# Final pass of the last feed-forward layer: residual add divided between the Vector engine and GpSimd, output stores adapted

A Trainium2 kernel in raw Bass, reviewed for correctness before it was run.

## The reference

~~~python
import numpy as np
import jax
import jax.numpy as jnp
def _softmax(x, axis=-1):
    return jax.nn.softmax(x, axis=axis)
def _gelu(x):
    return jax.nn.gelu(x, approximate=True)
def _silu(x):
    return jax.nn.silu(x)
def _sigmoid(x):
    return jax.nn.sigmoid(x)
def _layernorm(x, axis=-1, eps=1e-05):
    m = jnp.mean(x, axis=axis, keepdims=True)
    v = jnp.var(x, axis=axis, keepdims=True)
    return (x - m) / jnp.sqrt(v + eps)
def _scatter_add(tgt, idx, src, axis=0):
    return tgt.at[idx].add(src)
def _segment_sum(src, seg, n):
    return jax.ops.segment_sum(src, seg, n)
kernel_name = 'mk_macaron_d1_jaxref_r4_378d84'
def setup_inputs(seed: int=0):
    np.random.seed(seed)
    _w = jnp.asarray
    def _L0_attn_setup():
        import jax, jax.numpy as jnp
        import numpy as np
        import math
        B, L, D, N2 = (8, 1024, 256, 32)
        def s4d_kernel(log_dt, log_A_real, A_imag, C_real, C_imag, length):
            dt = jnp.exp(log_dt)[:, None]
            A = -jnp.exp(log_A_real) + 1j * A_imag
            dtA = A * dt
            C = (C_real + 1j * C_imag) * (jnp.exp(dtA) - 1.0) / A
            t = jnp.arange(length, dtype=jnp.float32)
            vand = jnp.exp(dtA[:, :, None] * t)
            K = 2.0 * jnp.einsum('dn,dnl->dl', C, vand).real
            return K
        key = jax.random.key(seed)
        ks = jax.random.split(key, 6)
        x = jax.random.normal(ks[0], (B, L, D), dtype=jnp.float32)
        log_dt = jax.random.uniform(ks[1], (D,), minval=math.log(0.001), maxval=math.log(0.1)).astype(jnp.float32)
        log_A_real = jnp.log(0.5 * jnp.ones((D, N2), jnp.float32))
        A_imag = math.pi * jnp.broadcast_to(jnp.arange(N2, dtype=jnp.float32), (D, N2))
        C_real = jax.random.normal(ks[2], (D, N2), dtype=jnp.float32)
        C_imag = jax.random.normal(ks[3], (D, N2), dtype=jnp.float32)
        W = jax.random.normal(ks[4], (D, D), dtype=jnp.float32) / jnp.sqrt(jnp.float32(D))
        b = jax.random.normal(ks[5], (D,), dtype=jnp.float32) * 0.01
        return dict(x=x, log_dt=log_dt, log_A_real=log_A_real, A_imag=A_imag, C_real=C_real, C_imag=C_imag, W=W, b=b)
    _L0_attn_in = _L0_attn_setup()
    def _L0_ffn_setup():
        import jax, jax.numpy as jnp
        import numpy as np
        D_IN, D_HID = (256, 1024)
        def _ternary(key, shape):
            return jax.random.randint(key, shape, -1, 2).astype(jnp.float32)
        def _tlin(x, w, s):
            return jnp.einsum('bsi,oi->bso', x, w) * s
        key = jax.random.key(seed)
        ks = jax.random.split(key, 12)
        inv = lambda fan: 1.0 / np.sqrt(fan).astype(np.float32)
        return {'x': jax.random.normal(ks[0], (4, 512, D_IN), dtype=jnp.float32), 'w1_w': _ternary(ks[1], (D_HID, D_IN)), 'w1_s': jax.random.uniform(ks[2], (D_HID,), dtype=jnp.float32) * inv(D_IN), 'w2_w': _ternary(ks[3], (D_HID, D_IN)), 'w2_s': jax.random.uniform(ks[4], (D_HID,), dtype=jnp.float32) * inv(D_IN), 'h1_w': _ternary(ks[5], (D_HID, D_HID)), 'h1_s': jax.random.uniform(ks[6], (D_HID,), dtype=jnp.float32) * inv(D_HID), 'h2_w': _ternary(ks[7], (D_HID, D_HID)), 'h2_s': jax.random.uniform(ks[8], (D_HID,), dtype=jnp.float32) * inv(D_HID), 'w3_w': _ternary(ks[9], (D_IN, D_HID)), 'w3_s': jax.random.uniform(ks[10], (D_IN,), dtype=jnp.float32) * inv(D_HID)}
    _L0_ffn_in = _L0_ffn_setup()
    _d = {'L0_attn_x': _L0_attn_in['x'], 'L0_attn_log_dt': _L0_attn_in['log_dt'], 'L0_attn_log_A_real': _L0_attn_in['log_A_real'], 'L0_attn_A_imag': _L0_attn_in['A_imag'], 'L0_attn_C_real': _L0_attn_in['C_real'], 'L0_attn_C_imag': _L0_attn_in['C_imag'], 'L0_attn_W': _L0_attn_in['W'], 'L0_attn_b': _L0_attn_in['b'], 'L0_ffn_w1_w': _L0_ffn_in['w1_w'], 'L0_ffn_w1_s': _L0_ffn_in['w1_s'], 'L0_ffn_w2_w': _L0_ffn_in['w2_w'], 'L0_ffn_w2_s': _L0_ffn_in['w2_s'], 'L0_ffn_h1_w': _L0_ffn_in['h1_w'], 'L0_ffn_h1_s': _L0_ffn_in['h1_s'], 'L0_ffn_h2_w': _L0_ffn_in['h2_w'], 'L0_ffn_h2_s': _L0_ffn_in['h2_s'], 'L0_ffn_w3_w': _L0_ffn_in['w3_w'], 'L0_ffn_w3_s': _L0_ffn_in['w3_s']}
    _x0 = _d['L0_attn_x']
    _d['L0_attn_x'] = jax.random.normal(jax.random.fold_in(jax.random.key(seed), 1), (4, 1024, 256), dtype=_x0.dtype)
    del _x0
    return _d
def reference(L0_attn_x, L0_attn_log_dt, L0_attn_log_A_real, L0_attn_A_imag, L0_attn_C_real, L0_attn_C_imag, L0_attn_W, L0_attn_b, L0_ffn_w1_w, L0_ffn_w1_s, L0_ffn_w2_w, L0_ffn_w2_s, L0_ffn_h1_w, L0_ffn_h1_s, L0_ffn_h2_w, L0_ffn_h2_s, L0_ffn_w3_w, L0_ffn_w3_s):
    def _L0_attn_ref(x, log_dt, log_A_real, A_imag, C_real, C_imag, W, b):
        import jax, jax.numpy as jnp
        import numpy as np
        import math
        B, L, D, N2 = (8, 1024, 256, 32)
        def s4d_kernel(log_dt, log_A_real, A_imag, C_real, C_imag, length):
            dt = jnp.exp(log_dt)[:, None]
            A = -jnp.exp(log_A_real) + 1j * A_imag
            dtA = A * dt
            C = (C_real + 1j * C_imag) * (jnp.exp(dtA) - 1.0) / A
            t = jnp.arange(length, dtype=jnp.float32)
            vand = jnp.exp(dtA[:, :, None] * t)
            K = 2.0 * jnp.einsum('dn,dnl->dl', C, vand).real
            return K
        Bb, Ll, Dd = x.shape
        K = s4d_kernel(log_dt, log_A_real, A_imag, C_real, C_imag, Ll)
        n_fft = 2 * Ll
        x_t = jnp.transpose(x, (0, 2, 1))
        k_f = jnp.fft.rfft(K, n=n_fft)
        x_f = jnp.fft.rfft(x_t, n=n_fft)
        y = jnp.fft.irfft(x_f * k_f[None], n=n_fft)[:, :, :Ll]
        y = jnp.transpose(y, (0, 2, 1))
        y = jax.nn.gelu(y, approximate=False)
        return y @ W.T + b
    def _L0_ffn_ref(x, w1_w, w1_s, w2_w, w2_s, h1_w, h1_s, h2_w, h2_s, w3_w, w3_s):
        import jax, jax.numpy as jnp
        import numpy as np
        D_IN, D_HID = (256, 1024)
        def _ternary(key, shape):
            return jax.random.randint(key, shape, -1, 2).astype(jnp.float32)
        def _tlin(x, w, s):
            return jnp.einsum('bsi,oi->bso', x, w) * s
        h = jax.nn.silu(_tlin(x, w1_w, w1_s)) * _tlin(x, w2_w, w2_s)
        h = jax.nn.gelu(_tlin(h, h1_w, h1_s), approximate=False)
        h = jax.nn.gelu(_tlin(h, h2_w, h2_s), approximate=False)
        return _tlin(h, w3_w, w3_s)
    x = L0_attn_x
    x = x + 0.5 * _L0_ffn_ref(_layernorm(x, axis=-1), L0_ffn_w1_w, L0_ffn_w1_s, L0_ffn_w2_w, L0_ffn_w2_s, L0_ffn_h1_w, L0_ffn_h1_s, L0_ffn_h2_w, L0_ffn_h2_s, L0_ffn_w3_w, L0_ffn_w3_s)
    x = x + _L0_attn_ref(_layernorm(x, axis=-1), L0_attn_log_dt, L0_attn_log_A_real, L0_attn_A_imag, L0_attn_C_real, L0_attn_C_imag, L0_attn_W, L0_attn_b)
    x = x + 0.5 * _L0_ffn_ref(_layernorm(x, axis=-1), L0_ffn_w1_w, L0_ffn_w1_s, L0_ffn_w2_w, L0_ffn_w2_s, L0_ffn_h1_w, L0_ffn_h1_s, L0_ffn_h2_w, L0_ffn_h2_s, L0_ffn_w3_w, L0_ffn_w3_s)
    return x
_drawn_inputs = setup_inputs
def setup_inputs(seed=0):
    import zlib
    import numpy as np
    out = dict(_drawn_inputs(seed))
    spreads = {'L0_attn_log_A_real': (-0.6931471824645996, 0.2)}
    factors = {}
    for name, (base, spread) in spreads.items():
        noise = np.random.default_rng([zlib.crc32(name.encode()), seed]).standard_normal(out[name].shape)
        drawn = base * np.exp(spread * noise) if base else spread * noise
        out[name] = jnp.asarray(drawn.astype(out[name].dtype))
    for name, factor in factors.items():
        out[name] = (out[name] * factor).astype(out[name].dtype)
    return out
~~~

## The kernel before

This version passed the check below.

Parts that the change does not touch are left out, as marked.

~~~python
import itertools
import math
from contextlib import ExitStack
import numpy as np
from concourse import mybir
P = 128
D = 256
HID = 1024
KH = HID // P
B = 4
L = 1024
NB = L // P
NT = B * NB
CH = 512
TPC = CH // P
NC = B * L // CH
PASSES = 2 * NC
NS = 32
DG = 64
F = 2 * P
EPS = 1e-5
F32 = mybir.dt.float32
F16 = mybir.dt.float16
I32 = mybir.dt.int32
ALU = mybir.AluOpType
ACT = mybir.ActivationFunctionType
AXX = mybir.AxisListType.X
E0, E1, E2 = 10, 7, 8
EQ = 12
EX, ED, EI, EY, EG, EW = 10, 12, 18, 0, 6, 10
EP, EK, EC = 12, 9, 12
POWERS = [P * j for j in range(1, NB)] + [1 << s for s in range(7)]
NP = len(POWERS)
# ... lines 34 to 37 left out
TWO_PI = 2.0 * math.pi
MAGIC = 12582912.0
PI_MAX = 3.1415925
# ... lines 41 to 44 left out
C_ID = 0
C_HALF = 130
C_POW = 138
C_SIGN = 152
C_DA = 160
C_IR = 416
C_WC = 672
C_WD = 928
C_END = 1056
FREQS = np.concatenate([np.arange(0, P, 2), np.arange(1, P, 2)])
TOKENS = np.array([P * (2 * (n % 4) + p // 64) + (p % 64 if n < 4 else P - 1 - p % 64) for n in range(NB) for p in range(P)])
# ... lines 56 to 89 left out
SLOTS = 26
H1, H2, REST = 0, 8, 16
MIXED = [("u", 0), ("u", 1), ("u", 2), ("u", 3), ("d", 0), ("u", 4), ("u", 5), ("d", 1), ("u", 6), ("u", 7)]
UPS = [REST + n for n, (what, _) in enumerate(MIXED) if what == "u"]
DOWNS = [REST + n for n, (what, _) in enumerate(MIXED) if what == "d"]
MIXED_GATES = [sum(what == "u" for what, _ in MIXED[:n + 1]) - 1 for n in range(len(MIXED))]
USES = [(what, m, l) for what, m in MIXED for l in range(2 if what == "u" else 1)]
EARLY = 3
WEIGHT_PIECES = 11
P_WH, P_W3 = 2, 10
STAGES = 4
POOL_CASTS = (1, 3, 5, 7, 9)
ACT_CASTS = (0, 2, 4, 6, 8, 10)
def T(i, s):
    return KH + SLOTS * i + s
CAST_AT = {2: 3, 4: 8, 6: 12, 8: 14, 10: 15}
AGAIN = {13: ((0, 1), (2, 3, 4, 5)), 14: ((6,), (7, 8, 9, 10))}
AGAIN_FROM = T(13, 4)
AGAIN_BESIDE = [650] * 6 + [0] * 3 + [650] * 15 + [0, 0]
TERNARY = range(6, 10)
CUBES_FROM = T(3, 12)
CUBES_BESIDE = [2600] * 16 + [800] * 4 + [2000, 800, 800, 2000, 800, 800]
SIN_AT = 28
PROJECTION_AT = 17
FIRST = 5
# ... lines 115 to 120 left out
TAPS_HIGH_AT, TAPS_LOW_AT = T(3, 9), T(3, 11)
SPECTRUM_AT = T(3, 13), T(3, 15), T(3, 22), T(3, 24)
SPECTRUM_COPY_AT = T(3, 14), T(3, 20), T(3, 23), T(3, 25)
SPECTRUM_OUT_AT = T(3, 25), T(3, 25), T(4, 2), T(4, 3)
XN_AT, XFOLD_AT, XHIGH_AT, XLOW_AT, XDFT_AT, XOUT_AT = (9, 10), 11, 12, 14, (16, 16, 17, 18), (17, 17, 18, 20)
PRODUCTS_AT, SUM_AT, YHIGH_AT, YLOW_AT, INVERSE_AT = 25, (12, 13), 14, 15, (18, 19)
YODD_AT, JOIN_AT, GELU_AT, GLOW_AT = (19, 20), (20, 20), (21, 23), 25
PROJECT_AT, RESIDUAL_AT = (0, 1, 2, 3), (1, 2, 3, 4)
BIAS_AT = 19
SUMS_AT, SCALES_AT = ((19, None), (3, 4)), 6
BESIDE = [0, 500, 2000, 2700, 2700, 2700, 2000, 6800] + [0, 500, 2000, 2700, 2700, 2700, 1000, 0]
BESIDE += [200, 200, 200, 2700, 2700, 200, 200, 1300, 200, 7300]
PAIRED = [1200, 2700, 3500, 3500, 3500, 3500] + BESIDE[6:25] + [2500]
TAPS_BESIDE = BESIDE[:14] + [2000, 0, 0, 0, 0, 0, 1300, 0, 0, 0, 0, 3000]
ROUNDS = (range(0, 3), range(3, 4))
RC = 16
FACTORS_HIGH_AT, FACTORS_LOW_AT = T(1, 20), T(1, 23)
SPREAD_AT = ((T(2, 2), T(2, 6), T(2, 11), T(2, 13), T(2, 20), T(2, 23)), (T(2, 8), T(2, 9)))
HALF_AT = ((T(2, 4), T(2, 9), T(2, 14), T(2, 19), T(3, 4), T(3, 6)), (T(2, 11), T(2, 15)))
MIX = ((0, 0), (0, 1), (1, 0))
FAST = 13
QD, HF = KH // 2, CH // 2
ROWS = [m + QD * r for m in range(QD) for r in range(2)]
G12, G11, G22, G21, T1, T3, T2, T4 = range(8)
U1, U3, U2 = T1, T3, T2
WIDE = 7 * HF
OPERAND = {1: G11, 2: G21, 3: G22, 4: T4, 5: T1, 6: T2, 7: T3}
T_PARTS = ((G11, T1), (T1, T2), (T2, T4 + 1))
PART_OF = {g: n for n, (lo, hi) in enumerate(T_PARTS) for g in range(lo, hi)}
PSUM_TILES = {"keep": None, "first": (2, 6), "middle": (5, 7), "last": (3, 4)}
SUMS_OF_WEIGHTS_AT = {T(12, 15): 0, T(13, 0): 1, T(13, 1): 2, T(13, 2): 3}
# ... lines 152 to 162 left out
N_QUAD_SPLITS = splits_before(PASSES, 1, 0, 0)
# ... lines 164 to 181 left out
N_FFN_SPLITS = 3 * KH * FAST + KH * (PASSES - FAST) + N_QUAD_SPLITS
N_SPLITS = N_FFN_SPLITS + 1 + 2 + 1 + 2 * B * 5
# ... lines 184 to 256 left out
def build_program(nc, x, w12, wh, w3, sc, s3, bias, wt, ks, cst, cst16, out):
    with ExitStack() as ctx:
        def sb(name, shape, dt=F32):
            return ctx.enter_context(nc.sbuf_tensor(name, shape, dt))
        def sem(name):
            return ctx.enter_context(nc.semaphore(name))
        wall = sb("wall", [P, 22528], F16)
        W12 = wall[:, 0:4096].rearrange("p (h l k n) -> p h l k n", h=2, l=2, k=2)
        WH = wall[:, 4096:20480].rearrange("p (l q k n) -> p l q k n", l=2, q=4, k=KH)
# ... lines 266 to 319 left out
        s_ = [small[:, 448 + 64 * i:512 + 64 * i] for i in range(9)]
        mm = cs[:, C_POW:C_POW + NP].unsqueeze(2).to_broadcast([P, NP, DG])
        zs = [arena[:, 9088:9088 + W14], arena[:, 9984:9984 + W14]]
        pb = stage[:, 4096:6144].bitcast(F16).rearrange("p (o n) -> p o n", o=4)
# ... lines 324 to 343 left out
        MAIN, WARM = 5, 14
        psf = [ctx.enter_context(nc.psum_tensor(f"psf{i}", [P, CH], F32)) for i in range(MAIN)]
        pss = [ctx.enter_context(nc.psum_tensor(f"pss{i}", [P, CH], F32)) for i in range(8 - MAIN)]
# ... lines 347 to 352 left out
        def stage_of(i):
            k = i % STAGES
            return kt.rearrange("p j d -> p (j d)") if k == 3 else stage[:, 2048 * k:2048 * (k + 1)]
        s_x = [sem(f"s_x{i}") for i in range(NC)]
        s_x0a, s_cst, s_scl, s_ks, s_s3, s_bb, s_wt, s_dft = (sem(f"s_{n}") for n in (
            "x0a", "cst", "scl", "ks", "s3", "bb", "wt", "dft"))
        s_w0 = [sem(f"s_w0{i}") for i in range(2)]
        s_st = [sem(f"s_st{i}") for i in range(STAGES)]
        s_again = [sem(f"s_again{i}") for i in range(2)]
        s_out = [sem(f"s_out{i}") for i in range(NC)]
        s_cast, s_castp, s_cast2, s_same = sem("s_cast"), sem("s_castp"), sem("s_cast2"), sem("s_same")
        s_up, s_hid, s_down = sem("s_up"), sem("s_hid"), sem("s_down")
        s_silu, s_gate, s_gelu, s_hi, s_lo = (sem(f"s_{n}") for n in ("silu", "gate", "gelu", "hi", "lo"))
        s_y, s_xup, s_sc, s_init = sem("s_y"), sem("s_xup"), sem("s_sc"), sem("s_init")
        s_ln, s_lnc, s_rs, s_rsc = sem("s_ln"), sem("s_lnc"), sem("s_rs"), sem("s_rsc")
        s_halved = sem("s_halved")
        s_nrm, s_phi, s_plo, s_t0 = sem("s_nrm"), sem("s_phi"), sem("s_plo"), sem("s_t0")
        s_tr = sem("s_tr")
        s_dve, s_pool = sem("s_dve"), sem("s_pool")
        s_ed, s_sin, s_half = sem("s_ed"), sem("s_sin"), sem("s_half")
        s_xn, s_xhi, s_yhi, s_ghi = sem("s_xn"), sem("s_xhi"), sem("s_yhi"), sem("s_ghi")
        s_pm, s_rnd, s_kt = ([sem(f"s_{n}{e}") for e in range(2)] for n in ("pm", "rnd", "kt"))
        s_spec, s_gd, s_xd, s_xf, s_inv, s_cg, s_proj = (sem(f"s_{n}") for n in (
            "spec", "gd", "xd", "xf", "inv", "cg", "proj"))
        s_yodd = sem("s_yt")
        s_c0, s_xb = sem("s_c0"), sem("s_xb")
        s_tile = {kind: sem(f"s_t{kind}") for kind in PSUM_TILES}
# ... lines 380 to 390 left out
        def bank_use(i, what, n=0):
            if what == "up":
                return 34 * i - 2 + USES.index(("u", n // 2, n % 2)) if i else n
            if what == "hid":
                return 16 + 34 * i + n
            return 34 * i + 32 + (USES.index(("d", n, 0)) if i + 1 < PASSES else n)
        def bank_free(n):
            if n < 16:
                return (s_gate if n % 2 else s_silu), n // 2 + 1
            i, s = divmod(n - 16, 34)
            if s < 16:
                return s_lo, tile(i, 1, s) + 1
            what, m, l = USES[s - 16] if i + 1 < PASSES else ("d", s - 16, 0)
            if what == "u":
                return (s_gate if l else s_silu), KH * (i + 1) + m + 1
            return s_xup, 2 * i + m + 1
        def source(p):
            i, s = divmod(p, 3 * KH)
# ... lines 409 to 414 left out
        FAST_USES, FAST_BANKS = fast_uses(bank_use(FAST, "hid") % MAIN)
        BANK_OF = dict(zip(FAST_USES, FAST_BANKS))
        def released(use):
# ... lines 418 to 422 left out
            if kind == "d":
                return s_xup, 2 * i + n + 1
            n = quad(i, n) + 1
            return {"keep": (s_kept, (n + 1) // 2), "first": (s_u1, n), "middle": (s_c22, n), "last": (s_c1221, n)}[kind]
        def fast_tile(*use):
            return fast_banks[BANK_OF[use]]
        def up_bank(i, n):
            return fast_tile("u", i, n) if i > FAST else psf[bank_use(i, "up", n) % MAIN]
        def down_bank(i, g):
            return fast_tile("d", i, g) if i >= FAST else psf[bank_use(i, "down", g) % MAIN]
        def at(a, g, n=1):
            return a[:, HF * g:HF * (g + n)]
# ... lines 435 to 438 left out
        def spread2(a):
            return a.unsqueeze(1).to_broadcast([P, 2, HF])
        def split_of(i, l, q, part=None):
            return splits_before(i, l, q, len(parts(l, q)) if part is None else part + 1)
        def words_free(i, l, q):
            if q >= 2:
# ... lines 445 to 448 left out
        def halves_to(i, l, q, part):
            lo, hi = parts(l, q)[part]
            if l == 1:
                a, z = HF * (lo - G11), HF * (hi - G11)
                return regions[q][:, a:z], regions[q][:, WIDE + a:WIDE + z], at(words[q % 2], lo, hi - lo)
            if hi - lo == 2:
                row = q + QD * (lo // 2)
                return hab[:, i % 2, row, 0, :], hab[:, i % 2, row, 1, :], at(words[q % 2], lo, 2)
            tiles = hab[:, i % 2, q:q + QD + 1:QD, :, :]
            return tiles[:, :, 0, :], tiles[:, :, 1, :], both(at(words[q % 2], 0, 4))
        def groups(i):
            return ((0, 2), (2, 1), (3, 1)) if i + 1 == PASSES else ((0, 2), (2, 2))
        def st_count(i):
            return 16 * (i // STAGES + (i % STAGES > 0))
        def cast_of(p):
            return (s_castp, POOL_CASTS.index(p) + 1) if p in POOL_CASTS else (s_cast, ACT_CASTS.index(p) + 1)
        mark, pmark = {}, {}
        def rates(ch):
            yield from ch.exp(exps, logs, *s2_)
            ch.mul(s_[4], ai, ed)
        def angles(ch):
            th, t1, t2 = (arena[:, W14 * i:W14 * (i + 1)] for i in (0, 2, 3))
            ch.mul(th.rearrange("p (m d) -> p m d", m=NP), s_[4].unsqueeze(1).to_broadcast([P, NP, DG]), mm)
            for quarter, dst in ((0.25, zs[0]), (0.0, zs[1])):
                yield
                ch.two(t1, th, 1.0 / TWO_PI, quarter, ALU.mult, ALU.add)
                ch.two(t1, t1, 1.0, MAGIC, ALU.mult, ALU.add)
# ... lines 476 to 483 left out
        def decays(ch):
            ch.fma(s_[3], ea, -1.0, ed, ALU.mult, ALU.mult)
            ch.mul(al.rearrange("p (m d) -> p m d", m=NP), s_[3].unsqueeze(1).to_broadcast([P, NP, DG]), mm)
            yield 1500
        def growth(ch):
# ... lines 489 to 581 left out
        def dve_program(e):
            w = Waits(e)
            ch = Chain(e, w, s_dve)
            now, strand_at = {"slot": 0}, {}
            def rows_of(i):
                c = i % NC
                return xr[:, TPC * c:TPC * (c + 1), :]
# ... lines 589 to 639 left out
            def sum_weights(which):
                a11, a12, a21, a22 = (WH[:, 1, 2 * r:2 * r + 2, QD * c:QD * (c + 1), :] for r in range(2) for c in range(2))
                s1, s2, s3, s4 = (t[:, :, :, :] for t in sums16)
                if which == 0:
                    w.wait_ge(s_castp, len(POOL_CASTS))
                    w.wait_ge(s_cast, len(ACT_CASTS))
                    w.wait_ge(s_dve, mark["products", 2 * B - 1][1])
                    w.wait_ge(s_c0, 2 * B)
                    e.tensor_tensor(s3, a11, a21, ALU.subtract).then_inc(s_wsum, 1)
# ... lines 649 to 672 left out
            def check_ternary():
                yield At(CUBES_FROM)
                w.wait_ge(s_rnd[1], 2 * len(ROUNDS[1]))
                for n, (p, h) in enumerate(itertools.product(TERNARY, range(2))):
                    kept16, cube = pieces[p][1][:, 1024 * h:1024 * (h + 1)], cubes[:, 1024 * h:1024 * (h + 1)]
# ... lines 678 to 722 left out
            def gate(i, m):
# ... lines 724 to 728 left out
                e.scalar_tensor_tensor(
                    out=ht[:, (KH * i + m) % 3, :], in0=up_bank(i, 2 * m + 1)[:, :], scalar=scf[:, 1, m:m + 1],
                    in1=sil[:, m % 2, :], op0=ALU.mult, op1=ALU.mult).then_inc(s_gate, 1)
            def down(i, g):
                t0, n = groups(i)[g]
                at = 2 * i + g
                rows = rows_of(i)[:, t0:t0 + n, :]
                v = down_bank(i, g)[:, 0:D * n].rearrange("p (t d) -> p t d", t=n)
                w.wait_ge(s_down, at + 1)
                w.wait_ge(s_sc, 5)
                e.tensor_tensor(v, v, s3b[:, :].unsqueeze(1).to_broadcast([P, n, D]), ALU.mult).then_inc(s_y, 1)
                w.wait_ge(s_y, at + 1)
                if i < NC:
                    w.wait_ge(s_x[i], 16)
                else:
                    w.wait_ge(s_dve, mark["x2", (i - NC) // 2][1])
                e.tensor_tensor(rows, rows, v, ALU.add).then_inc(s_xup, 1)
            def sums(i):
                c, rows = i % NC, rows_of(i)
                for t in range(TPC):
                    if i == 0:
                        w.wait_ge(s_x[0] if t >= 2 else s_x0a, 16)
                    elif i < NC:
                        w.wait_ge(s_x[c], 16)
                    else:
                        w.wait_ge(s_dve, mark["x2", c // 2][1])
                    e.bn_stats(st6[:, 0, t, :], rows[:, t, :]).then_inc(s_ln, 1)
                w.wait_ge(s_ln, 8 * i + 4)
                for t in range(TPC):
                    e.bn_aggr(mv[:, 0, t, :], st6[:, 0, t, :]).then_inc(s_ln, 1)
                return 2300
            def norm_first():
                w.wait_ge(s_rs, 2)
                for t in range(TPC):
                    e.tensor_scalar(xnp[:, t, :], rows_of(0)[:, t, :], mv[:, 0, t, 0:1], rs[:, 0, t:t + 1],
                                    ALU.subtract, ALU.mult).then_inc(s_nrm, 1)
            def low_first(k):
# ... lines 766 to 824 left out
            def conv_sums(b, part):
                rows = xr[:, NB * b:NB * (b + 1), :]
                tiles = range(TPC * part, TPC * (part + 1))
                w.wait_ge(s_xup, 4 * b + 4)
                for t in tiles:
                    e.bn_stats(st6[:, 1 + part, t % TPC, :], rows[:, t, :]).then_inc(s_lnc, 1)
# ... lines 831 to 913 left out
            def bias_rows(b):
                rows = xr[:, NB * b:NB * (b + 1), :]
                w.wait_ge(s_bb, 16)
                w.wait_ge(s_xn, 2 * NB * (b + 1))
                e.tensor_tensor(rows, rows, bb[:, :].unsqueeze(1).to_broadcast([P, NB, D]), ALU.add).then_inc(s_xb, 1)
                return 2300
            def residual(b, pair):
# ... lines 921 to 934 left out
            def fixed(i, s):
# ... lines 936 to 938 left out
                if t == KH - 1:
                    w.wait_ge(s_s3, 16)
                    e.tensor_scalar(s3b[:, :], s3b[:, :], 0.5 * 2.0 ** -E2, None, ALU.mult).then_inc(s_sc, 1)
                if t == PROJECTION_AT + 2:
                    w.wait_ge(s_half, 1)
# ... lines 944 to 997 left out
            for n, e2 in enumerate((-E0, E1 - E0, -E1, -E2)):
                e.tensor_scalar(scf[:, n, :], scr[:, n, :], 2.0 ** e2, None, ALU.mult).then_inc(s_sc, 1)
            w.wait_ge(s_sc, 4)
            for k in range(2):
                low_first(k)
# ... lines 1003 to 1009 left out
            for i in range(PASSES):
                if i >= FAST:
                    fast_layers(i)
                else:
                    for s in range(2 * KH):
                        split_low(tile(i, 1, s))
                        slot(i, s)
                if i + 1 < PASSES:
                    behind = 0
                    for n, (what, m) in enumerate(MIXED):
                        if what == "u":
                            gate(i + 1, m)
                        if i >= FAST and n == 1:
                            low_quad(i, 2, 3)
                        last = MIXED_GATES[n] - (what == "u" and m + 1 < KH)
                        while behind <= last:
                            split_low_x(i + 1, behind)
                            behind += 1
                        if what == "d":
                            down(i, m)
                        slot(i, REST + n)
                else:
                    assert strand.over and cubed.over and checked.over and mark["ternary"] < T(4, 9)
                    low_quad(i, 2, 3)
                    w.wait_ge(s_lo, N_FFN_SPLITS - N_QUAD_SPLITS)
                    w.wait_ge(s_loq, N_QUAD_SPLITS)
                    ch.after()
                    e.tensor_tensor(los[:, :], los[:, :], los[:, :], ALU.mult).then_inc(s_fl, 1)
                    w.wait_ge(s_fl, 1)
                    e.tensor_scalar(los[:, :], los[:, :], 1e30, None, ALU.is_lt).then_inc(s_fl, 1)
                    w.wait_ge(s_fl, 2)
                    e.reduce_sum(tot[:, 0:1], los[:, :], AXX).then_inc(s_fl, 1)
                    e.reduce_sum(tot[:, 1:2], bad[:, :], AXX).then_inc(s_fl, 1)
                    w.wait_ge(s_fl, 4)
                    e.tensor_tensor(tot[:, 0:1], tot[:, 0:1], tot[:, 1:2], ALU.subtract).then_inc(s_fl, 1)
                    for g in range(len(groups(i))):
                        down(i, g)
                        if g == 0:
                            w.wait_ge(s_fl, 6)
                            e.tensor_scalar(flag[:, :], fast_tile("flag", i, 0)[0:1, 0:1], float(P * N_SPLITS), None,
                                            ALU.not_equal).then_inc(s_flag, 1)
        def pool_program(e):
            w = Waits(e)
            ch = Chain(e, w, s_pool)
            now = {"slot": 0}
            def scales_of(i):
                r, n = rs[:, 0, :], 4 * i - 2
                w.wait_ge(s_ln, 8 * (i + 1))
                e.tensor_scalar(r, mv[:, 0, :, 1], EPS, 1.0, ALU.add, ALU.mult).then_inc(s_rs, 1)
                if i:
                    e.tensor_scalar(rn[:, 0, :], mv[:, 0, :, 0], -1.0, 0.0, ALU.mult, ALU.add).then_inc(s_rs, 1)
                w.wait_ge(s_rs, n + 2 if i else 1)
                w.wait_ge(s_halved, 1)
                e.tensor_tensor(r, r, half[:, :], ALU.pow).then_inc(s_rs, 1)
# ... lines 1064 to 1080 left out
            def powers():
                yield At(mark["z"][0])
                w.wait_ge(s_cast, len(ACT_CASTS))
                w.wait_ge(s_cast2, 3)
                for o in range(4):
# ... lines 1086 to 1088 left out
                yield At(mark["pj"][0])
                w.wait_ge(s_dve, mark["pj"][1])
                for n, c in enumerate(ROUNDS[0]):
                    for time in doubled(ch, 0, c):
# ... lines 1093 to 1096 left out
            def first_products(u):
                ds = slice(P * (u % 2), P * (u % 2 + 1))
                yield At(T(FIRST + u - 1, PRODUCTS_AT))
                w.wait_ge(s_xf, 4 * (u + 1))
                w.wait_ge(s_dve, mark["xlo", u][1])
                if u:
                    w.wait_ge(s_dve, mark["y", u - 1][1])
                    w.wait_ge(s_inv, 2 * u)
                ch.done(e.tensor_tensor(xf[:, 0], xf[:, 1], xf[:, 2], ALU.add))
                yield 2600
                ch.after()
                total = ch.done(e.tensor_tensor(
                    acc[:, 0], xf[:, 0], g3[:, 0, 0, ds].unsqueeze(1).to_broadcast([P, NB, P]), ALU.mult))
                yield 2600
                for j in range(1, NB):
# ... lines 1112 to 1115 left out
                    k = ch.done(e.tensor_tensor(
                        tv, xf[:, 0, 0:NB - j], g3[:, 0, j, ds].unsqueeze(1).to_broadcast([P, NB - j, P]), ALU.mult))
                    yield 300 + 2.3 * P * (NB - j)
                    ch.after(k)
                    add = e.tensor_tensor(acc[:, 0, j:NB], acc[:, 0, j:NB], tv, ALU.add)
                    if j + 1 == NB:
                        add.then_inc(s_c0, 1)
                    else:
                        total = ch.done(add)
                    yield 300 + 2.3 * P * (NB - j)
                pmark["products", u] = now["slot"], ch.n
            def beside():
                yield from powers()
                for u in range(2 * B):
                    yield from first_products(u)
            strand = Strand(beside())
            e.memset(half[:, :], -0.5).then_inc(s_halved, 1)
            scales_of(0)
            w.wait_ge(s_nrm, TPC)
            w.wait_ge(s_w0[0], 16)
            e.tensor_copy(W12[:, 0, 1, :, 0:D], first_w[:, 1, :, 0:D]).then_inc(s_cast2, 1)
            w.wait_ge(s_w0[1], 16)
            for l in range(2):
                e.tensor_copy(W12[:, 0, l, :, D:2 * D], first_w[:, l, :, D:2 * D]).then_inc(s_cast2, 1)
            cast(1)
            w.wait_ge(s_ks, 16)
            for n, _ in enumerate(rates(ch)):
                if n == 4:
# ... lines 1144 to 1151 left out
                    cast((5, 7, 9)[n])
            pmark["angles"] = 0, ch.n
            for i in range(PASSES):
                for s in range(SLOTS):
                    now["slot"] = T(i, s)
                    if 0 < i < PASSES - 1 and s == norm_slots(i)[0]:
                        scales_of(i + 1)
                    b = (i - FIRST + 1) // 2
                    if (i - FIRST) % 2 and s == SCALES_AT and 0 <= b < B:
                        conv_scales(b)
                    strand.run(now["slot"], 1700 if s in UPS else 3400)
            assert strand.over
        def act_program(e):
            w = Waits(e)
            def cast_first():
                w.wait_ge(s_w0[0], 16)
                e.activation(W12[:, 0, 0, :, 0:D], first_w[:, 0, :, 0:D], ACT.Copy).then_inc(s_cast, 1)
            def cast(p):
                w.wait_ge(s_st[p % STAGES], st_count(p))
                e.activation(pieces[p][1], stage_of(p), ACT.Copy).then_inc(s_cast, 1)
            def silu(i, m):
                n = KH * i + m
                w.wait_ge(s_sc, 4)
                w.wait_ge(s_up, 2 * n + 1)
                w.wait_ge(s_gate, n - 1)
                e.activation(sil[:, m % 2, :], up_bank(i, 2 * m)[:, :], ACT.Silu,
                             scale=scf[:, 0, m:m + 1]).then_inc(s_silu, 1)
            def split_high(p):
# ... lines 1180 to 1265 left out
            def tables():
# ... lines 1267 to 1271 left out
                yield At(FACTORS_HIGH_AT)
                w.wait_ge(s_dve, mark["pj"][1])
                for q in range(2):
                    e.activation(pb[:, 2 * q, :], pj[q].rearrange("p d h j -> p (d h j)"), ACT.Copy,
                                 scale=2.0 ** EP).then_inc(s_half, 1)
            def spread(r, n):
                c = 2 * ROUNDS[r][0] + n
                w.wait_ge(s_pool, pmark["zero"][1])
                w.wait_ge(s_dve, mark["pb"][1])
                if n > 1:
                    w.wait_ge(s_rnd[r], n - 1)
# ... lines 1283 to 1296 left out
            def taps_high():
                w.wait_ge(s_kt[0], 8 * len(ROUNDS[0]))
                w.wait_ge(s_kt[1], 8 * len(ROUNDS[1]))
                e.activation(k16[:, 0, :], kt.rearrange("p j d -> p (j d)"), ACT.Copy,
                             scale=2.0 ** EK).then_inc(s_half, 1)
# ... lines 1302 to 1306 left out
            def x_normed(u, part):
# ... lines 1308 to 1310 left out
                if not u:
                    w.wait_ge(s_spec, 8)
                    w.wait_ge(s_tern, 2 * len(TERNARY))
                dst = (arena[:, 0:512], xnb)[part]
                for t in range(TPC):
                    e.activation(dst[:, P * t:P * (t + 1)], xr[:, NB * b + TPC * part + t, P * dh:P * (dh + 1)], ACT.Identity,
                                 bias=rn[:, 1 + part, t:t + 1], scale=rs[:, 1 + part, t:t + 1]).then_inc(s_xn, 1)
            def x_high(u):
                w.wait_ge(s_dve, mark["xfold", u][1])
                w.wait_ge(s_xd, 4 * u)
                for o, rows in enumerate((slice(0, 64), slice(64, P))):
                    e.activation(x16[rows, o, :], arena[rows, 0:1024], ACT.Copy, scale=2.0 ** EX).then_inc(s_xhi, 1)
            def x_out(u, n):
                o, part = divmod(n, 2)
                w.wait_ge(s_xd, 4 * u + n + 1)
                if u:
                    w.wait_ge(s_dve, mark["products", u - 1][1])
                e.activation(xf[:, 1 + part, o::2, :],
                             pss[n % 3][:, :].rearrange("p (n d) -> p n d", n=4), ACT.Copy,
                             scale=2.0 ** -(EX + ED)).then_inc(s_xf, 1)
            def y_high(u):
                w.wait_ge(s_dve, mark["y", u][1])
                for q, flat in enumerate((yr_flat, yl_flat)):
                    e.activation(y16[q][:, 0, :], flat, ACT.Copy, scale=2.0 ** (EY - EK - EC)).then_inc(s_yhi, 1)
# ... lines 1335 to 1337 left out
            def gelu_high(u, half):
                cols = slice(D * half, D * (half + 1))
                y = pss[1 + half][:, :].rearrange("p (o n) -> p o n", o=2)
                g = g16[u % 2][:, 0, :].rearrange("p (o n) -> p o n", o=2)[:, :, cols]
                w.wait_ge(s_dve, mark["join", u, half][1])
                e.activation(y, y, ACT.Gelu, scale=2.0 ** -(EY + EI)).then_inc(s_cg, 1)
                w.wait_ge(s_cg, 2 * u + half + 1)
# ... lines 1345 to 1420 left out
        def pe_program(e):
# ... lines 1422 to 1491 left out
            def product(i, q, p, out, ks):
# ... lines 1493 to 1496 left out
                for k in ks:
                    w.wait_ge(s_loq, split_of(i, 1, k, PART_OF[g] if len(parts(1, k)) == 3 else None))
                    if p in (1, 2, 4):
                        stationary = WH[:, 1, q // 2 + 2 * (p == 4), k + QD * (p != 1), ms]
# ... lines 1501 to 1549 left out
            def fast_down(i, t, bank, half, rows, count):
                for m in rows:
# ... lines 1552 to 1556 left out
                    if m == ROWS[-1] and count:
                        ins.then_inc(s_down, 1)
            def down(i, t, bank, half, ks, count):
                w.wait_ge(*cast_of(P_W3))
                for k in ks:
# ... lines 1562 to 1566 left out
                    if k == KH - 1 and count:
                        ins.then_inc(s_down, 1)
            def rounds(r):
                marks, done = ((pmark, s_pool), (mark, s_dve))[r]
# ... lines 1571 to 1583 left out
            def spectrum(q):
                w.wait_ge(s_dft, 16)
                w.wait_ge(s_dve, mark["k16"][1])
                bank = side(q % 2, s_gd, 2 * q + 1)
                for lo, hi in ((0, 2),) if q else ((0, 1), (1, 2)):
# ... lines 1589 to 1600 left out
            def x_transform(u, n):
                o, part = divmod(n, 2)
                w.wait_ge(s_dve, mark["xlo", u][1])
                bank, moving = side(n % 3, s_xf, 4 * u + n + 1), x16[:, o, CH * (1 - part):CH * (2 - part)]
                for k, at in enumerate((P * part, 2 * P * (1 + o) + P * part)):
                    ins = e.matmul(bank[:, :], dft16[:, at:at + P], moving, start=(k == 0), stop=(k == 1))
                ins.then_inc(s_xd, 1)
            def inverse(u, half):
                w.wait_ge(s_dve, mark["ylo", u][1])
                bank = side(1 + half, s_dve, mark["glo", u, half][1])
                for n in range(4):
# ... lines 1612 to 1617 left out
            def projection(b, pair):
                w.wait_ge(s_dve, mark["w"][1])
                w.wait_ge(s_dve, mark["glo", 2 * b + 1, 1][1])
                bank = side(pair % 3, s_dve, mark["residual", b, pair][1])
                for t in (2 * pair, 2 * pair + 1):
# ... lines 1623 to 1682 left out
            for g, (t0, n) in enumerate(groups(i)):
                for t in range(t0, t0 + n):
                    fast_down(i, t, banks[g], D * (t - t0), ROWS if t == 1 else ROWS[6:], t + 1 == t0 + n)
                if g == 0:
                    w.wait_ge(s_fl, 5)
# ... lines 1688 to 1690 left out
        def sp_program(e, flagged):
# ... lines 1692 to 1698 left out
            def load_x(c):
                e.dma_start(xr[:, TPC * c:TPC * (c + 1), :], xv[:, TPC * c:TPC * (c + 1), :]).then_inc(s_x[c], 16)
            def turn(i):
                for k in range(2):
                    w.wait_ge(s_plo, 2 * i + k + 1)
                    w.wait_ge(s_up, 2 * KH * i)
                    e.dma_start_transpose(h0[:, k, :, :].rearrange("p h (t n) -> p (h t) n", t=TPC),
                                          xpair).then_inc(s_tr, 16)
            e.dma_start(xr[:, 0:2, :], xv[:, 0:2, :]).then_inc(s_x0a, 16)
            e.dma_start(xr[:, 2:4, :], xv[:, 2:4, :]).then_inc(s_x[0], 16)
            e.dma_start(cs[:, 0:C_DA], cst[:, 0:C_DA]).then_inc(s_cst, 16)
            for h in range(2):
# ... lines 1711 to 1717 left out
            load_piece(4)
            e.dma_start(s3b[:, :], s3.unsqueeze(0).to_broadcast([P, D])).then_inc(s_s3, 16)
            e.dma_start(bb[:, :], bias.unsqueeze(0).to_broadcast([P, D])).then_inc(s_bb, 16)
            e.dma_start(wt_raw, wt).then_inc(s_wt, 16)
            for p in range(5, WEIGHT_PIECES):
                load_piece(p)
            e.dma_start(cs[:, C_DA:C_END].bitcast(F16), cst16).then_inc(s_dft, 16)
            load_x(2)
            def load_again(p):
                if p >= 2:
                    w.wait_ge(s_same, 4 * (p - 1))
                else:
                    for c in range(4):
                        w.wait_ge(s_out[c], 16 * len(groups(NC + c)))
                e.dma_start(again[p % 2], pieces[p][0]).then_inc(s_again[p % 2], 16)
            for i in range(PASSES):
                if i == 4:
                    w.wait_ge(s_dve, mark["gd", 3][1])
                    for c in range(5, NC):
                        load_x(c)
                before, behind = AGAIN.get(i, ((), ()))
                for p in before:
                    load_again(p)
                if i + 1 < PASSES:
                    turn(i + 1)
                for p in behind:
                    load_again(p)
                if i == 0:
                    w.wait_ge(s_dve, mark["w"][1])
                    load_x(3)
                    load_x(4)
                for g, (t0, n) in enumerate(groups(i) if i >= NC else ()):
                    c = i - NC
                    if i + 1 == PASSES and t0 + n == TPC:
                        w.wait_ge(s_flag, 1)
                        e.load(flagged, flag[0:1, 0:1])
                    w.wait_ge(s_xup, 2 * i + g + 1)
                    e.dma_start(ov[:, TPC * c + t0:TPC * c + t0 + n, :],
                                xr[:, TPC * c + t0:TPC * c + t0 + n, :]).then_inc(s_out[c], 16)
        def general(e, me):
            steps = {"turn": 0, "moved": 0, "before": None}
            ch = Chain(e, Waits(e), s_chain)
            def mine(who, n=1):
                before = steps["before"]
                steps["turn"] += n
                steps["before"] = s_turn, steps["turn"]
                if who == me and before:
                    e.wait_ge(*before)
                return who == me
# ... lines 1767 to 1799 left out
            def table_steps():
# ... lines 1801 to 1803 left out
                if mine("dve"):
                    e.tensor_scalar(s3b[:, :], s3b[:, :], 2.0 ** E2, None, ALU.mult).then_inc(s_turn, 1)
                chained([angle_steps()])
                if mine("act", 2):
# ... lines 1808 to 1870 left out
            def feed_forward(c):
# ... lines 1872 to 1885 left out
                for m in range(KH):
# ... lines 1887 to 1892 left out
                    if mine("act"):
                        e.activation(sil[:, 0, :], psf[0][:, :], ACT.Silu, scale=scr[:, 0, m:m + 1]).then_inc(s_turn, 1)
                    if mine("dve"):
                        e.scalar_tensor_tensor(out=hidden32(0, m), in0=psf[1][:, :], scalar=scr[:, 1, m:m + 1],
                                               in1=sil[:, 0, :], op0=ALU.mult, op1=ALU.mult).then_inc(s_turn, 1)
                for l in range(2):
                    for m in range(KH):
# ... lines 1900 to 1909 left out
                for g in range(2):
# ... lines 1911 to 1919 left out
                    if mine("dve"):
                        e.tensor_tensor(v, psf[0][:, :].rearrange("p (t d) -> p t d", t=2),
                                        s3b[:, :].unsqueeze(1).to_broadcast([P, 2, D]), ALU.mult).then_inc(s_turn, 1)
                    if mine("dve"):
                        e.tensor_tensor(pair, pair, v, ALU.add).then_inc(s_turn, 1)
            def convolution(b):
# ... lines 1926 to 1983 left out
                if mine("dve"):
                    e.tensor_tensor(rows, rows, bb[:, :].unsqueeze(1).to_broadcast([P, NB, D]),
                                    ALU.add).then_inc(s_turn, 1)
                for pair in range(4):
# ... lines 1988 to 1998 left out
            table_steps()
            for c in range(NC):
                move(xr[:, TPC * c:TPC * (c + 1), :], xv[:, TPC * c:TPC * (c + 1), :])
            for c in range(NC):
                feed_forward(c)
            for b in range(B):
                convolution(b)
            for c in range(NC):
                feed_forward(c)
                move(ov[:, TPC * c:TPC * (c + 1), :], xr[:, TPC * c:TPC * (c + 1), :])
            if me == "sp":
                e.wait_ge(*steps["before"])
        block = ctx.enter_context(nc.Block())
        def all_out(e):
            for c in range(NC):
                e.wait_ge(s_out[c], 16 * len(groups(NC + c)))
        def unless_exact(e, me):
            e.wait_ge(s_flag, 1)
            with e.register(f"flag_{me}") as r:
                e.load(r, flag[0:1, 0:1])
                with e.If_ne(r, 0):
                    general(e, me)
        @block.vector
        def _(e):
            dve_program(e)
            unless_exact(e, "dve")
        @block.gpsimd
        def _(e):
# ... lines 2027 to 2047 left out
def kernel(**inputs):
# ... lines 2049 to 2072 left out
    args = [nc.dram_tensor(n, v.shape, F16 if v.dtype == np.float16 else F32, kind="ExternalInput").ap()
            for n, v in arrays.items()]
    args.append(nc.dram_tensor("out", (B, L, D), F32, kind="ExternalOutput").ap())
# ... lines 2076 to 2081 left out
~~~

## The change

In the last pass, the scaled down-projection is written from PSUM into the `sil` buffer, which is idle by then, instead of back into PSUM. This lets GpSimd, which cannot read PSUM, add the first two token tiles to the residual while the Vector engine goes on with the flag and the other two tiles. The Vector engine then adds tiles 2 and 3 in one instruction, and the output of the last chunk goes out in two stores instead of three. A new semaphore `s_xend` marks the Vector engine's add, and `stores(i)` replaces `groups(i)` wherever output transfers are counted.

~~~diff
--- before.py
+++ after.py
@@ -363,8 +363,9 @@
         s_cast, s_castp, s_cast2, s_same = sem("s_cast"), sem("s_castp"), sem("s_cast2"), sem("s_same")
         s_up, s_hid, s_down = sem("s_up"), sem("s_hid"), sem("s_down")
         s_silu, s_gate, s_gelu, s_hi, s_lo = (sem(f"s_{n}") for n in ("silu", "gate", "gelu", "hi", "lo"))
         s_y, s_xup, s_sc, s_init = sem("s_y"), sem("s_xup"), sem("s_sc"), sem("s_init")
+        s_xend = sem("s_xend")
         s_ln, s_lnc, s_rs, s_rsc = sem("s_ln"), sem("s_lnc"), sem("s_rs"), sem("s_rsc")
         s_halved = sem("s_halved")
         s_nrm, s_phi, s_plo, s_t0 = sem("s_nrm"), sem("s_phi"), sem("s_plo"), sem("s_t0")
         s_tr = sem("s_tr")
@@ -459,8 +460,10 @@
         def groups(i):
             return ((0, 2), (2, 1), (3, 1)) if i + 1 == PASSES else ((0, 2), (2, 2))
         def st_count(i):
             return 16 * (i // STAGES + (i % STAGES > 0))
+        def stores(i):
+            return ((0, 2), (2, 2))
         def cast_of(p):
             return (s_castp, POOL_CASTS.index(p) + 1) if p in POOL_CASTS else (s_cast, ACT_CASTS.index(p) + 1)
         mark, pmark = {}, {}
         def rates(ch):
@@ -742,8 +745,18 @@
                     w.wait_ge(s_x[i], 16)
                 else:
                     w.wait_ge(s_dve, mark["x2", (i - NC) // 2][1])
                 e.tensor_tensor(rows, rows, v, ALU.add).then_inc(s_xup, 1)
+            last_part = sil[:, 0:2, :].rearrange("p a (t d) -> p (a t) d", t=2)
+            def last_scaled(g):
+                t0, n = groups(PASSES - 1)[g]
+                at = 2 * (PASSES - 1) + g
+                w.wait_ge(s_down, at + 1)
+                w.wait_ge(s_sc, 5)
+                e.tensor_tensor(
+                    last_part[:, t0:t0 + n, :],
+                    down_bank(PASSES - 1, g)[:, 0:D * n].rearrange("p (t d) -> p t d", t=n),
+                    s3b[:, :].unsqueeze(1).to_broadcast([P, n, D]), ALU.mult).then_inc(s_y, 1)
             def sums(i):
                 c, rows = i % NC, rows_of(i)
                 for t in range(TPC):
                     if i == 0:
@@ -1042,13 +1055,16 @@
                     e.reduce_sum(tot[:, 1:2], bad[:, :], AXX).then_inc(s_fl, 1)
                     w.wait_ge(s_fl, 4)
                     e.tensor_tensor(tot[:, 0:1], tot[:, 0:1], tot[:, 1:2], ALU.subtract).then_inc(s_fl, 1)
                     for g in range(len(groups(i))):
-                        down(i, g)
+                        last_scaled(g)
                         if g == 0:
                             w.wait_ge(s_fl, 6)
                             e.tensor_scalar(flag[:, :], fast_tile("flag", i, 0)[0:1, 0:1], float(P * N_SPLITS), None,
                                             ALU.not_equal).then_inc(s_flag, 1)
+                    w.wait_ge(s_y, 2 * i + 3)
+                    rows = rows_of(i)[:, 2:4, :]
+                    e.tensor_tensor(rows, rows, last_part[:, 2:4, :], ALU.add).then_inc(s_xend, 1)
         def pool_program(e):
             w = Waits(e)
             ch = Chain(e, w, s_pool)
             now = {"slot": 0}
@@ -1127,8 +1143,9 @@
             def beside():
                 yield from powers()
                 for u in range(2 * B):
                     yield from first_products(u)
+            last_part = sil[:, 0:2, :].rearrange("p a (t d) -> p (a t) d", t=2)
             strand = Strand(beside())
             e.memset(half[:, :], -0.5).then_inc(s_halved, 1)
             scales_of(0)
             w.wait_ge(s_nrm, TPC)
@@ -1160,8 +1177,12 @@
                     if (i - FIRST) % 2 and s == SCALES_AT and 0 <= b < B:
                         conv_scales(b)
                     strand.run(now["slot"], 1700 if s in UPS else 3400)
             assert strand.over
+            rows = xr[:, TPC * (NC - 1):TPC * (NC - 1) + 2, :]
+            w.wait_ge(s_dve, mark["x2", B - 1][1])
+            w.wait_ge(s_y, 2 * (PASSES - 1) + 1)
+            e.tensor_tensor(rows, rows, last_part[:, 0:2, :], ALU.add).then_inc(s_xup, 1)
         def act_program(e):
             w = Waits(e)
             def cast_first():
                 w.wait_ge(s_w0[0], 16)
@@ -1727,9 +1748,9 @@
                 if p >= 2:
                     w.wait_ge(s_same, 4 * (p - 1))
                 else:
                     for c in range(4):
-                        w.wait_ge(s_out[c], 16 * len(groups(NC + c)))
+                        w.wait_ge(s_out[c], 16 * len(stores(NC + c)))
                 e.dma_start(again[p % 2], pieces[p][0]).then_inc(s_again[p % 2], 16)
             for i in range(PASSES):
                 if i == 4:
                     w.wait_ge(s_dve, mark["gd", 3][1])
@@ -1745,14 +1766,17 @@
                 if i == 0:
                     w.wait_ge(s_dve, mark["w"][1])
                     load_x(3)
                     load_x(4)
-                for g, (t0, n) in enumerate(groups(i) if i >= NC else ()):
+                for g, (t0, n) in enumerate(stores(i) if i >= NC else ()):
                     c = i - NC
                     if i + 1 == PASSES and t0 + n == TPC:
                         w.wait_ge(s_flag, 1)
                         e.load(flagged, flag[0:1, 0:1])
-                    w.wait_ge(s_xup, 2 * i + g + 1)
+                    if i + 1 == PASSES and g:
+                        w.wait_ge(s_xend, 1)
+                    else:
+                        w.wait_ge(s_xup, 2 * i + g + 1)
                     e.dma_start(ov[:, TPC * c + t0:TPC * c + t0 + n, :],
                                 xr[:, TPC * c + t0:TPC * c + t0 + n, :]).then_inc(s_out[c], 16)
         def general(e, me):
             steps = {"turn": 0, "moved": 0, "before": None}
@@ -2010,9 +2034,9 @@
                 e.wait_ge(*steps["before"])
         block = ctx.enter_context(nc.Block())
         def all_out(e):
             for c in range(NC):
-                e.wait_ge(s_out[c], 16 * len(groups(NC + c)))
+                e.wait_ge(s_out[c], 16 * len(stores(NC + c)))
         def unless_exact(e, me):
             e.wait_ge(s_flag, 1)
             with e.register(f"flag_{me}") as r:
                 e.load(r, flag[0:1, 0:1])
~~~

## The check

The check is the build for the chip, then a run in the instruction-level simulator with its race detector on. The run must end, and the outputs must be finite and agree with the reference within bounds. The ways it can end:

A. it passes
B. a data race: two accesses to the same memory (SBUF, PSUM or DRAM) that nothing orders, a PSUM bank conflict among them
C. a semaphore race: a wait that different increments can meet, or an increment or clear that is not ordered with a wait and can change what the wait sees
D. deadlock or hang: instructions wait on each other for ever, whether the build finds the cycle, the simulator stops, or the run times out
E. NaN or inf turns up in an output or on the way
F. wrong values: finite, but they differ from the reference by more than the check allows
G. a read of memory that was never written or still holds another tile's data, or an access out of bounds
H. the build refuses the kernel: no space, an operand or instruction that the hardware rules do not allow, or a check of the builder such as low-precision accumulation
I. the chip stops the program with an error

## The review, before the run

Sizes: NC = 8, PASSES = 16, so the last pass is i = 15, on chunk 7, which is `xr` tiles 28 to 31.

**`s_y`.** Passes 0 to 14 raise it twice each in `down`, giving 30. `last_scaled(0..2)` brings it to 31, 32 and 33. GpSimd waits for `2 * (PASSES - 1) + 1` = 31, which means `last_part[:, 0:2]` is written. The Vector engine waits for `2 * i + 3` = 33 before it reads `last_part[:, 2:4]`, so its same-engine read-after-write is fenced.

**`s_xup`.** It stands at 30 after pass 14, and GpSimd raises it to 31. SP's first store waits for `2*i + g + 1` = 31. Its second store waits for `s_xend` >= 1 instead.
- Two engines now increment `s_xup`. GpSimd's increment follows `s_y` = 31, and the Vector instruction behind that value comes after `down(14, 1)` in an in-order queue. The 30th increment therefore always precedes the 31st, and no wait for 30 can be met by the wrong one.
- The kernel already has such a handover: five Vector increments of `s_fl`, then one on PE's side.

**`s_xup` no longer reaches 32 or 33.** `released` gives `s_xup, 2 * i + n + 1` for a down bank, so a later user of bank ("d", 15, 1) or ("d", 15, 2) would hang. Only the flag's bank is allocated after those groups, and it is not one of theirs. The flag product comes between the last products of group 0 and those of the others. If it took group 0's bank, the wait would be for 31, which GpSimd supplies without needing the flag. There is no cycle.

**`sil` reuse.** Its last writer is ACT in `silu(15, 7)`, and its last reader is the Vector engine in `gate(15, 7)`, during pass 14's mixed phase. `last_scaled` runs on that same Vector queue, after `w.wait_ge(s_down, at + 1)`. No other shown user of `sil` remains outside `general`, which is entered only on a nonzero flag.
- `sil` is live during pass 14's downs, so it should not share bytes with the weights or `hab` that PE is still reading for groups 1 and 2.
- The view has 2 × 512 = 4 × 256 columns, and the groups write tiles 0:2, 2:3 and 3:4, so every element is written before it is read.

**`xr` tiles 28 and 29 on GpSimd.**
- Their last write is the convolution residual. It is covered by `w.wait_ge(s_dve, mark["x2", B - 1][1])`, and the Vector program is traced first, so the mark exists.
- The Vector `bn_stats` reads precede `s_y` = 31 in program order.
- The normalising reads precede pass 15's ups, hence `s_down` = 31, hence `s_y` = 31.

**`xr` tiles 30 and 31 on the Vector engine.** The new add has no `s_dve` wait beside it. However, `sums(15)` already waited for `mark["x2", 3]` on the same engine. These tiles are disjoint from GpSimd's and from the first store.

**Output counts.** `stores` always has two entries, so each `s_out[c]` receives 32. `all_out` and `load_again` both ask for 32. Chunks 0 to 3 of `load_again` had two groups before as well.

**Flag.** SP's test `t0 + n == TPC` now holds at g = 1. The Vector engine writes the flag after `last_scaled(0)` and `s_fl` >= 6, and no wait there depends on SP.

**Hardware rules.** `last_scaled` has one PSUM input and an SBUF output. GpSimd touches only SBUF, as the PSUM page of the Trainium skill requires. All operands span 128 partitions from the same start. `rearrange("p a (t d) -> p (a t) d")` merges contiguous dimensions, a form already used for `h0`.

**Numerics.** The multiply and add are unchanged in fp32, provided `sil` takes the default F32 of `sb`. Its allocation line is not shown.

Least trusted: the pairing of `s_xup` across two engines with `sil` as the handover buffer. The lines above close both, except for aliasing in omitted allocations.

Chances: A 87%, B 4%, C 3%, D 2%, E 0.5%, F 1.5%, G 1%, H 1%, I 0%.

Forecast: A

## The result

The version passed the check. It also gave the right result on a Trainium2 chip.

## Which parts matter

Each of these was run through the same check:

- the change without its part at lines 1131 to 1164 (from `strand = Strand(beside())`) of the kernel before: deadlocked ("DeadlockException: Deadlock detected! / simulate(): machine quiescent with 5 timeline(s) still parked — deadlock: /   core 0 I-21510: parked on SemWait { wait: SyncWait { sync_type: semaphore, id: 145, ant_name: Some("s_xup"), wait_mode: sem_ge_imm, wait_value: Some(31), wait_reg: None }, receive_overhead_ns: 0 }")
- the change without its part at lines 1754 to 2014 (from `w.wait_ge(s_xup, 2 * i + g + 1)`) of the kernel before: deadlocked ("DeadlockException: Deadlock detected! / simulate(): machine quiescent with 5 timeline(s) still parked — deadlock: /   core 0 I-21517: parked on SemWait { wait: SyncWait { sync_type: semaphore, id: 145, ant_name: Some("s_xup"), wait_mode: sem_ge_imm, wait_value: Some(32), wait_reg: None }, receive_overhead_ns: 0 }")

## Why

The hand-over works because each value that the new waits on `s_y`, `s_xup` and `s_xend` ask for has a single source, and the two engines work on disjoint tiles.

**`s_xup` at 31.** Passes 0 to 14 bring it to 30, two per pass from `down`. In the last pass `down` is no longer called, so the only further increment is GpSimd's `e.tensor_tensor(rows, rows, last_part[:, 0:2, :], ALU.add).then_inc(s_xup, 1)`. In code order, SP's first store of that pass asks for 2·15 + 0 + 1 = 31. The run without the GpSimd part decides this: it parked on `s_xup` with `wait_value: Some(31)`. The tool does not name the engine, but the printed store wait is one that then has no source.

**`s_xup` never reaches 32.** SP's second store therefore has to wait on something else: `w.wait_ge(s_xend, 1)`. With that part reverted, the loop over `stores(i)` remained and its g = 1 trip asked for 31 + 1. That run parked with `wait_value: Some(32)`. The same revert also put `groups` back in `all_out`, which would ask for 48 on `s_out[7]` where two stores give 32. The message printed names only the wait for 32, so that second fault is not shown by itself.

**Why a separate semaphore.** In the printed lines the Vector engine's final add waits for `s_y` and not for GpSimd's add; whether the omitted lines of the flag product order the two is not shown. Unless they do, had it raised `s_xup` too, it could have supplied 31 first, and SP could have stored tiles 28 and 29 before GpSimd finished them. This slip was not run.

**`last_part`, across engines.** GpSimd's `w.wait_ge(s_y, 2 * (PASSES - 1) + 1)` is 31. `s_y` stands at 30 after pass 14, and `last_scaled(0)`, which fills tiles 0 and 1, makes it 31. A wait one lower would let GpSimd read `sil` before the product is there; not run.

**`last_part`, on the Vector engine.** Groups 1 and 2 fill tiles 2 and 3 and bring `s_y` to 32 and 33. `w.wait_ge(s_y, 2 * i + 3)` is 33, so both writes are fenced. The Trainium skill's page "VectorE: DVE Perf Modes" says that program order alone does not make a same-engine read-after-write safe. Asking for 32 would leave tile 3 unfenced; not run.

**`xr`.** GpSimd updates tiles 28 and 29, the Vector engine 30 and 31. The convolution's write is ordered by `w.wait_ge(s_dve, mark["x2", B - 1][1])` on GpSimd, and on the Vector engine by the same wait inside `sums(15)`.

**Output counts.** The SP loop, `load_again` and `all_out` now all use `stores`, so every chunk gives and expects 32. PE and `last_scaled` keep the three groups of `groups(15)`, so `s_down` still reaches 33.

**Not settled.** The allocation of `sil` is omitted, so its freedom from aliasing rests on the pass. No run with the `x2` wait or the 33 removed is shown. Nothing shown says that the fallback `general`, which reuses `sil` and `xr`, was entered after this change. No timing is shown, so whether the split saves time is open.

## On a chip

A simulator pass leaves open how the GpSimd add, which reads two SBUF inputs, interleaves with Vector instructions: the Trainium skill's page "SBUF — State Buffer" describes their shared ports as an exclusive lock. That changes when each add finishes, while the printed code orders the adds after the products by `s_y` and the two stores after the adds by `s_xup` and `s_xend`. The version also gave the right result on a Trainium2 chip, which speaks for the runs made there; nothing shown says that they entered the fallback path.

## The review in hindsight

The forecast was right. The deciding step was the count of `s_xup`: "It stands at 30 after pass 14, and GpSimd raises it to 31", followed by the remark that it "no longer reaches 32 or 33". The two runs with a part left out parked on exactly 31 and 32.

One argument was left thin. The review records that the second store waits on `s_xend` "instead", but does not say why a separate semaphore is needed. No printed wait puts the Vector engine's add after GpSimd's, so a shared `s_xup` might have reached 31 from the wrong engine. The printed waits of the two adds were enough to raise this.

The review also set the fallback aside because `general` "is entered only on a nonzero flag". That is sound for a run with a zero flag, but says nothing about `sil` and `xr` on the fallback path.

## What to carry to other kernels

When an instruction that raises a counting semaphore moves to another engine, recount the final value and compare it with every wait that names the semaphore: here one missing source parked a wait at 31, and one wait left unchanged parked at 32. When the number of stores changes, change every place that counts their completions together. Data that GpSimd must read has to leave PSUM first, and the buffer that receives it needs a semaphore to its reader; when the reader is the same Vector engine that wrote it, a wait or an explicit drain is still needed.
